# A change to a kernel

A Trainium2 kernel in raw Bass. Each change is traced through the code before it is run; then its result is given, and at the end why.

## The inputs

From the reference program:

~~~python
kernel_name = 'mk_xattn_ffn_d1_seqx_r8_ee8f6a'
~~~

The reference program's inputs, by name, type and shape:

~~~text
x: float32 [4, 256, 128]
ctx_1024: float32 [4, 256, 128]
L0_xattn_Wq: float32 [128, 128]
L0_xattn_bq: float32 [128]
L0_xattn_Wk: float32 [128, 128]
L0_xattn_bk: float32 [128]
L0_xattn_Wv: float32 [128, 128]
L0_xattn_bv: float32 [128]
L0_xattn_Er: float32 [256, 8]
L0_ffn_gate: float32 [128, 8]
L0_ffn_W1: float32 [8, 128, 256]
L0_ffn_b1: float32 [8, 256]
L0_ffn_W2: float32 [8, 256, 128]
L0_ffn_b2: float32 [8, 128]
~~~

## The kernel

This version passes the check below. Parts that the changes do not touch are left out, as marked.

~~~python
from contextlib import ExitStack
import numpy as np
from concourse import mybir
F32 = mybir.dt.float32
BF16 = mybir.dt.bfloat16
ALU = mybir.AluOpType
ACT = mybir.ActivationFunctionType
AX = mybir.AxisListType
B, S, D, H, DH = 4, 256, 128, 16, 8
E, HID = 8, 256
P = 128
TILES = B * S // P
ROWS = 8
GROUPS = 4
BLOCK = ROWS * GROUPS
BLOCKS = B * S // BLOCK
PER_BATCH = S // BLOCK
PER_TILE = P // BLOCK
CHUNKS = 2 * E
K_ROWS = ROWS * DH + ROWS
ER_W = S + BLOCK
MASKED = -1e30
EPS = 1e-5
SCALE = float(DH) ** -0.5
TIE = 1.2e-38
HT_BUFS = 3
def shape_constants():
    part = np.arange(P)
    row_mask = (part[:, None] % ROWS == np.arange(ROWS)).astype(np.float32)
    head_mask = (part[:, None] // DH == np.arange(H)).astype(np.float32)
    mask_rows = (np.arange(ROWS)[:, None] == np.tile(np.arange(ROWS), H)).astype(np.float32)
    mask_er = np.where(np.arange(ER_W)[None, :] - np.arange(ROWS)[:, None] >= S, MASKED, 0.0).astype(np.float32)
    i, j = np.meshgrid(np.arange(E), np.arange(E), indexing="ij")
    tie = np.broadcast_to(np.where(j < i, TIE, 0.0).astype(np.float32).reshape(1, E * E), (P, E * E))
    wide = np.concatenate([np.eye(P, dtype=np.float32), row_mask, head_mask, tie], axis=1)
    return {"const_wide": np.ascontiguousarray(wide), "const_rows": mask_rows, "const_er": mask_er}
ORDER = [(0, k) for k in range(PER_TILE)]
for _b in range(B - 1):
    for _i in range(PER_TILE):
        ORDER += [(_b, PER_BATCH - 1 - _i), (_b + 1, _i)]
ORDER += [(B - 1, PER_BATCH - 1 - _i) for _i in range(PER_TILE)]
TILE_OF = [2 * b + k // PER_TILE for b, k in ORDER]
FIRST_BLOCK = [TILE_OF.index(u) for u in range(TILES)]
LAST_BLOCK = [max(n for n in range(BLOCKS) if TILE_OF[n] == u) for u in range(TILES)]
JOBS = [[0]] + [[2 * j - 1, 2 * j] for j in range(1, B)] + [[TILES - 1]]
def units_of(n):
    keys = BLOCK * (ORDER[n][1] + 1)
    return [(c, c * P, min(P, keys - c * P)) for c in range((keys + P - 1) // P)]
FFN_AFTER = [8 * b + 19 for b in range(B - 2)]
UNITS_BEFORE = [0]
for _n in range(BLOCKS):
    UNITS_BEFORE.append(UNITS_BEFORE[-1] + len(units_of(_n)))
KV, LN_T, Q, Q_T, ROWS_0, ROWS_1, ROWS_2, ROWS_3 = range(8)
VALUES_T, LN2_T, GATE, GATE_T = range(4)
LAG = 2
VW = 32
WARM = (12, 1, 3, 3, 7, 0, 2)
PREP_AT = {n: [] for n in range(BLOCKS)}
for _n, _steps in enumerate([[(0, ROWS_2), (0, ROWS_3)], [(1, KV)], [(1, LN_T), (1, Q)], [(1, Q_T)],
                             [(1, ROWS_0), (1, ROWS_1)], [(1, ROWS_2)], [(1, ROWS_3), (2, KV)],
                             [(2, LN_T)], [(2, Q)], [(2, Q_T)], [(2, ROWS_0)], [(2, ROWS_1)]]):
    PREP_AT[_n] = _steps
for _i, _step in enumerate([(2, ROWS_2), (2, ROWS_3), (3, KV), (3, LN_T), (3, Q), (3, Q_T), (3, ROWS_0),
                            (3, ROWS_1), (3, ROWS_2), (3, ROWS_3)]):
    PREP_AT[12 + _i] = [_step]
TILE_AT = {n: [] for n in range(BLOCKS)}
for _j, _tiles in enumerate(JOBS[:-1]):
    for _u in _tiles:
        TILE_AT[8 * _j + (6 if _u % 2 or _j == B - 1 else 7)].append((_j, VALUES_T, _u))
    for _step in (LN2_T, GATE, GATE_T):
        _n = 8 * _j + 7 + _step - (_j == B - 1)
        if _n < BLOCKS:
            TILE_AT[_n].append((_j, _step, None))
def tile_count(j, step, u=None):
    before = sum(len(tiles) + 3 for tiles in JOBS[:j])
    return before + (JOBS[j].index(u) + 1 if step == VALUES_T else len(JOBS[j]) + step)
def build(nc, t):
    ctx = ExitStack()
    with ctx:
        def sb(name, shape, dt=F32):
            return ctx.enter_context(nc.sbuf_tensor(name, shape, dt))
        def ps(name, shape, dt=F32):
            return ctx.enter_context(nc.psum_tensor(name, shape, dt))
        def sem(name):
            return ctx.enter_context(nc.semaphore(name))
# ... lines 86 to 115 left out
        qT = sb("qT", [D, 2, P])
        q_expand = sb("q_expand", [P, 2, H, ROWS * DH])
        q_rows = sb("q_rows", [K_ROWS, 2, 2, P // ROWS, H, ROWS])
        q_heads = sb("q_heads", [D, 2, 2, P // ROWS, H, ROWS])
# ... lines 120 to 179 left out
        prep_done = sem("prep_done")
        prep_copied = sem("prep_copied")
        rows_copied = sem("rows_copied")
        expanded0 = sem("expanded0")
        expanded = sem("expanded")
        odd_copied = sem("odd_copied")
        heads0_ready = sem("heads0_ready")
        heads1_ready = sem("heads1_ready")
        scores_done = sem("scores_done")
        max_ready = sem("max_ready")
        exp_done = sem("exp_done")
        turned = sem("turned")
        turned_copied = sem("turned_copied")
        pv_done = sem("pv_done")
# ... lines 194 to 201 left out
        tile_copied = sem("tile_copied")
        top_ready = sem("top_ready")
        gate_exp_ready = sem("gate_exp_ready")
        gates_ready = sem("gates_ready")
# ... lines 206 to 212 left out
        def _(sp):
            x_in = t["x"].rearrange("b (s p) d -> p (b s) d", p=P)
            out = t["out"].rearrange("b (s p) d -> p (b s) d", p=P)
            sp.dma_start(x_sb[:, 0:2, :], x_in[:, 0:2, :]).then_inc(x_loaded, 16)
            sp.dma_start(ctxT[:, 0:S], t["ctxT"][:, 0:S]).then_inc(kv_loaded, 16)
            sp.dma_start(wqT[:, :], t["wqT"]).then_inc(wq_loaded, 16)
            sp.dma_start(er_shift[0:ROWS * DH, :], t["er_rows"]).then_inc(er_loaded, 16)
            sp.dma_start(er_shift[ROWS * DH:K_ROWS, :], t["const_er"]).then_inc(er_loaded, 16)
            sp.dma_start(x_sb[:, 2:TILES, :], x_in[:, 2:TILES, :]).then_inc(rest_loaded, 16)
            sp.dma_start(ctxT[:, S:B * S], t["ctxT"][:, S:B * S]).then_inc(rest_loaded, 16)
            sp.dma_start(w1[:, :, :], t["w1"].rearrange("e d h -> d e h")).then_inc(ffn_loaded, 16)
            sp.dma_start(w2[:, :, :], t["w2"].rearrange("e (c p) d -> p (e c) d", p=P)).then_inc(ffn_loaded, 16)
            sp.dma_start(b1_col[:, :], t["b1T"]).then_inc(ffn_loaded, 16)
            sp.dma_start(b2_sb[:, :], t["b2"]).then_inc(ffn_loaded, 16)
            sp.dma_start(gate_sb[:, :], t["gate"]).then_inc(ffn_loaded, 16)
            for b in range(B):
                sp.wait_ge(added, E * (b + 1))
                sp.dma_start(out[:, 2 * b:2 * b + 2, :], x1[:, 2 * b:2 * b + 2, :]).then_inc(stored, 16)
            sp.wait_ge(stored, 16 * B)
        @block.gpsimd
        def _(pool):
            pool.memset(zeros[:, :], 0.0).then_inc(zeroed, 1)
            pool.memset(minus_half[:, :], -0.5).then_inc(filled, 1)
            pool.memset(v_one[:, :, :, DH:DH + 1], 1.0).then_inc(filled, 1)
            pool.memset(v_one[:, :, :, DH + 1:VW], 0.0).then_inc(filled, 1)
            pool.wait_ge(filled, 3)
            pool.wait_ge(var_ready, 1)
            pool.tensor_tensor(rstd[:, 0:2], var_eps[:, 0:2], minus_half[:, 0:2], ALU.pow).then_inc(rstd_ready, 1)
            pool.memset(probsT[:, 0, :, :], 0.0).then_inc(filled, 1)
            pool.memset(probsT[:, 2, :, :], 0.0).then_inc(filled, 1)
            def expand(u):
                s = u % 2
                if s == 0 or u == 1:
                    pool.wait_ge(prep_copied, 4 * (u // 2) + Q + 1)
                if u >= 2:
                    pool.wait_ge(prep_done, 8 * (u // 2 - 1) + (ROWS_1 if s == 0 else ROWS_3) + 1)
                pool.tensor_tensor(
                    q_expand[:, s, :, :].rearrange("p h (r d) -> p h r d", r=ROWS),
                    q_sb[:, s, :].rearrange("p (h d) -> p h d", h=H).unsqueeze(2).to_broadcast([P, H, ROWS, DH]),
                    row_mask.unsqueeze(1).unsqueeze(3).to_broadcast([P, H, ROWS, DH]),
                    ALU.mult).then_inc(expanded, 1)
            def heads1(b):
                pool.wait_ge(prep_copied, 4 * b + Q_T + 1)
                if b >= 2:
                    pool.wait_ge(scores_done, LAST_BLOCK[2 * (b - 2) + 1] + 1)
                pool.tensor_tensor(
                    q_heads[:, b % 2, 1, :, :, :],
                    qT[:, 1, :].rearrange("p (g r) -> p g r", r=ROWS).unsqueeze(2).to_broadcast([P, P // ROWS, H, ROWS]),
                    head_mask.unsqueeze(1).unsqueeze(3).to_broadcast([P, P // ROWS, H, ROWS]),
                    ALU.mult).then_inc(heads1_ready, 1)
            def power(j):
                pool.wait_ge(var2_ready, j + 1)
                w = len(JOBS[j])
                pool.tensor_tensor(rstd2[:, 0:w], var_eps2[:, 0:w], minus_half[:, 0:w], ALU.pow
                                   ).then_inc(rstd2_ready, 1)
            pool.wait_ge(const_loaded, 16)
            expand(1)
            heads1(0)
            pool.wait_ge(var_ready, 2)
            pool.tensor_tensor(rstd[:, 2:TILES], var_eps[:, 2:TILES], minus_half[:, 2:TILES], ALU.pow
                               ).then_inc(rstd_ready, 1)
            for b in range(1, B):
                expand(2 * b)
                expand(2 * b + 1)
                heads1(b)
                power(b - 1)
            power(B - 1)
            power(B)
        @block.tensor
        def _(pe):
            def prep(b, step):
                out_ps = prep_bank(b, step)
                if step == KV:
                    pe.wait_ge(kv_loaded, 48)
                    if b > 0:
                        pe.wait_ge(rows_copied, 4 * b)
                        pe.wait_ge(rest_loaded, 32)
                    pe.matmul(out_ps[:, 0:S], wkT[:, :], ctxT[:, b * S:(b + 1) * S], start=True, stop=True)
                    for s in range(2):
                        out = out_ps[:, S + s * P:S + (s + 1) * P]
                        mm = pe.matmul(out, ctxT[:, b * S + s * P:b * S + (s + 1) * P], wvT[:, :],
                                       start=True, stop=True)
                elif step == LN_T:
                    if b > 0:
                        pe.wait_ge(prep_copied, 4 * b + LN_T)
                    else:
                        pe.wait_ge(const_loaded, 16)
                    pe.wait_ge(xn_ready, 2 * b + 2)
                    for s in range(2):
                        mm = pe.transpose(out_ps[:, s * P:(s + 1) * P], xn[:, 2 * b + s, :], ident)
                elif step == Q:
                    pe.wait_ge(prep_copied, 4 * b + Q)
                    pe.wait_ge(wq_loaded, 16)
                    for s in range(2):
                        out = out_ps[:, s * P:(s + 1) * P]
                        mm = pe.matmul(out, xnT[:, s * P:(s + 1) * P], wqT[:, :], start=True, stop=True)
                elif step == Q_T:
                    pe.wait_ge(prep_copied, 4 * b + Q_T)
                    for s in range(2):
                        mm = pe.transpose(out_ps[:, s * P:(s + 1) * P], q_sb[:, s, :], ident)
                else:
                    i = step - ROWS_0
                    s = i // 2
                    if b > 0 and i > 0:
                        pe.wait_ge(rows_copied, 4 * b + i)
                    else:
                        pe.wait_ge(prep_copied, 4 * b + (KV + 1 if i else 4))
                    if b == 0 and s == 0:
                        pe.wait_ge(expanded0, 1)
                    else:
                        pe.wait_ge(expanded, 2 * b + s)
                    for j in range(4):
                        h = 8 * (i % 2) + 2 * j
                        pair = q_expand[:, s, h:h + 2, :].rearrange("p h c -> p (h c)")
                        mm = pe.transpose(out_ps[:, j * P:(j + 1) * P], pair, ident)
                mm.then_inc(prep_done, 1)
            def scores(n):
                b, k = ORDER[n]
                s = k // PER_TILE
                if n == FIRST_BLOCK[2 * b + s]:
                    pe.wait_ge(rows_copied, 4 * b + 2 * s + 2)
                    pe.wait_ge(prep_copied, 4 * b + KV + 1)
                    if n == 0:
                        pe.wait_ge(odd_copied, 2)
                        pe.wait_ge(heads0_ready, 1)
                    elif s == 0:
                        pe.wait_ge(heads0_ready, b + 2)
                    else:
                        pe.wait_ge(heads1_ready, b + 1)
                if n == 1:
                    pe.wait_ge(heads0_ready, 2)
                if n == 0:
                    pe.wait_ge(er_loaded, 32)
                    pe.wait_ge(mask_loaded, 16)
                if n >= 2:
                    pe.wait_ge(exp_done, n - 1)
                if n > FFN_AFTER[0]:
                    ffns = sum(n > at for at in FFN_AFTER)
                    pe.wait_ge(relu_done, E * ffns)
                    pe.wait_ge(added, E * ffns)
                keys = BLOCK * (k + 1)
                for g in range(GROUPS):
                    row0 = BLOCK * k + ROWS * g
                    seen = row0 + ROWS
                    group = (row0 - P * s) // ROWS
                    pe.matmul(sc[n % 2][:, g, 0:keys],
                              q_rows[:, b % 2, s, group, :, :].rearrange("p h r -> p (h r)"),
                              er_shift[:, S - 1 - row0:S - 1 - row0 + keys],
                              start=True, stop=False, skip_group_check=True)
                    mm = pe.matmul(sc[n % 2][:, g, 0:seen],
                                   q_heads[:, b % 2, s, group, :, :].rearrange("p h r -> p (h r)"),
                                   kT[:, b, 0:seen], start=False, stop=True, skip_group_check=True)
                mm.then_inc(scores_done, 1)
            def turn(n):
                pe.wait_ge(exp_done, n + 1)
                for c, key0, keys in units_of(n):
                    unit = UNITS_BEFORE[n] + c
                    if unit >= 2:
                        pe.wait_ge(turned_copied, unit - 1)
                    for g in range(GROUPS):
                        mm = pe.transpose(pt[unit % 2][0:keys, g * P:(g + 1) * P],
                                          probs[:, n % 3, g, key0:key0 + keys], ident)
                    mm.then_inc(turned, 1)
            def values(u):
                b, s = divmod(u, 2)
                pe.wait_ge(turned_copied, UNITS_BEFORE[LAST_BLOCK[u] + 1])
                if u == 0:
                    pe.wait_ge(filled, 5)
                elif s or u == TILES - 1:
                    pe.wait_ge(tile_copied, 3 * ((u + 1) // 2))
                else:
                    pe.wait_ge(pv_copied, u)
                pe.wait_ge(prep_copied, 4 * b + KV + 1)
                for m in range(H // 4):
                    for c in range(s + 1):
                        for q in range(4):
                            mm = pe.matmul(tile_ps[VW * q:VW * (q + 1), P * m:P * (m + 1)],
                                           v_one[:, 2 * b + c, 4 * m + q, :], probsT[:, s + c, 4 * m + q, :],
                                           start=(c == 0), stop=(c == s), tile_position=(0, VW * q))
                mm.then_inc(pv_done, 1)
            def tile(j, step, u):
                last = JOBS[j][-1]
                if step == VALUES_T:
                    pe.wait_ge(pv_copied, last + 1)
                    if u > JOBS[j][0]:
                        pe.wait_ge(pv_used, u)
                    for m in range(H // 4):
                        mm = pe.transpose(tile_ps[:, P * m:P * (m + 1)], pv_sb[:, u % 2, m, :], ident)
                elif step == LN2_T:
                    pe.wait_ge(pv_used, last + 1)
                    pe.wait_ge(xn2_ready, j + 1)
                    for i in range(len(JOBS[j])):
                        mm = pe.transpose(tile_ps[:, P * i:P * (i + 1)], xn2[:, i, :], ident)
                elif step == GATE:
                    pe.wait_ge(tile_copied, 3 * j + 1)
                    pe.wait_ge(ffn_loaded, 80)
                    for i, u in enumerate(JOBS[j]):
                        mm = pe.matmul(tile_ps[:, E * i:E * (i + 1)], xn2T[:, u, :], gate_sb[:, :],
                                       start=True, stop=True)
                else:
                    pe.wait_ge(tile_copied, 3 * j + 2)
                    pe.wait_ge(gates_ready, j + 1)
                    for i, u in enumerate(JOBS[j]):
                        mm = pe.transpose(tile_ps[0:E, P * i:P * (i + 1)], gates[:, u, :], ident)
                mm.then_inc(tile_done, 1)
            def bias2(b):
                pe.wait_ge(tile_copied, 3 * (b + 2))
                pe.wait_ge(added, E * b)
                for s in range(2):
                    mm = pe.matmul(o_ps[1][:, s, :], gatesT[:, 2 * b + s, :], b2_sb[:, :],
                                   start=True, stop=True)
                mm.then_inc(bias2_done, 1)
            def hidden(b, e):
                i = E * b + e
                if e == 0:
                    pe.wait_ge(tile_copied, 3 * (b + 1) + 1)
                    if b < len(FFN_AFTER):
                        pe.wait_ge(exp_done, FFN_AFTER[b])
                if i >= 2:
                    pe.wait_ge(relu_done, i - 1)
                tok = xn2T[:, 2 * b:2 * b + 2, :].rearrange("p t n -> p (t n)")
                for c in range(2):
                    mm = pe.matmul(h_ps[i % 2][:, c, :], w1[:, e, P * c:P * (c + 1)], tok, start=True, stop=True)
                mm.then_inc(h_done, 1)
            def expert(b, e):
                i = E * b + e
                pe.wait_ge(relu_done, i + 1)
                if e == 0:
                    pe.wait_ge(exp_done, min(FFN_AFTER[b] + 1 if b < len(FFN_AFTER) else BLOCKS, BLOCKS))
                if e == 1:
                    pe.wait_ge(bias2_added, b + 1)
                if i >= 2:
                    pe.wait_ge(added, i - 1)
                for s in range(2):
                    for c in range(2):
                        mm = pe.matmul(o_ps[i % 2][:, s, :], hT[:, i % HT_BUFS, c, s * P:(s + 1) * P],
                                       w2[:, 2 * e + c, :], start=(c == 0), stop=(c == 1))
                mm.then_inc(expert_done, 1)
            def ffn(b):
                hidden(b, 0)
                hidden(b, 1)
                expert(b, 0)
                bias2(b)
                for e in range(1, E):
                    if e + 1 < E:
                        hidden(b, e + 1)
                    expert(b, e)
            def keep_clock(count):
                for _ in range(count):
                    pe.matmul(sc[0][:, 0:2, :].rearrange("p g n -> p (g n)"), zeros[:, 0:P], zeros[:, P:],
                              start=True, stop=True)
            pe.wait_ge(zeroed, 1)
            keep_clock(WARM[0])
            for step in range(ROWS_2):
                prep(0, step)
                keep_clock(WARM[1 + step])
            for n in range(BLOCKS):
                scores(n)
                for b, step in PREP_AT[n]:
                    prep(b, step)
                for job_step in TILE_AT[n]:
                    tile(*job_step)
                if n >= LAG:
                    turn(n - LAG)
                if n - LAG in LAST_BLOCK:
                    values(LAST_BLOCK.index(n - LAG))
                if n in FFN_AFTER:
                    ffn(FFN_AFTER.index(n))
            b = B - 2
            turn(BLOCKS - 2)
            tile(B - 1, GATE, None)
            hidden(b, 0)
            turn(BLOCKS - 1)
            hidden(b, 1)
            tile(B - 1, GATE_T, None)
            expert(b, 0)
            bias2(b)
            hidden(b, 2)
            values(TILES - 1)
            expert(b, 1)
            for e, step in ((3, VALUES_T), (4, LN2_T), (5, GATE), (6, GATE_T)):
                hidden(b, e)
                tile(B, step, TILES - 1)
                expert(b, e - 1)
            hidden(b, 7)
            expert(b, 6)
            hidden(b + 1, 0)
            expert(b, 7)
            hidden(b + 1, 1)
            expert(b + 1, 0)
            bias2(b + 1)
            for e in range(1, E):
# ... lines 505 to 508 left out
        def _(act):
# ... lines 510 to 515 left out
            act.dma_start(q_rows[ROWS * DH:K_ROWS, :, :, :, :, :].rearrange("p a s g h r -> p (a s g) (h r)"),
                          t["const_rows"].unsqueeze(1).to_broadcast([ROWS, 4 * P // ROWS, P])
                          ).then_inc(mask_loaded, 16)
            def rows_out(b, i):
                act.wait_ge(prep_done, 8 * b + ROWS_0 + i + 1)
                s, h0 = i // 2, 8 * (i % 2)
                src = prep_bank(b, ROWS_0 + i)[:, :].rearrange("p (j g r) -> p j g r", j=4, r=ROWS)
                dst = q_rows[:, b % 2, s, :, h0:h0 + 8, :].rearrange("p g (j o) r -> p o j g r", o=2)
                last = act.activation(dst[0:64, 0, :, :, :], src[0:64, :, :, :], ACT.Copy)
                if b or s:
                    last = act.activation(dst[0:64, 1, :, :, :], src[64:128, :, :, :], ACT.Copy)
                last.then_inc(rows_copied, 1)
            def exponents(n):
                act.wait_ge(max_ready, n + 1)
                if n >= 3:
                    act.wait_ge(turned, UNITS_BEFORE[n - 2])
                keys = BLOCK * (ORDER[n][1] + 1)
                for g in range(GROUPS):
                    last = act.activation(probs[:, n % 3, g, 0:keys], sc[n % 2][:, g, 0:keys], ACT.Exp,
                                          bias=neg_max[:, n % 4, g:g + 1])
                last.then_inc(exp_done, 1)
            def values_out(u):
                act.wait_ge(pv_done, u + 1)
                act.activation(pv_sb[:, u % 2, :, :].rearrange("p m n -> p (m n)"), tile_ps[:, :], ACT.Copy
                               ).then_inc(pv_copied, 1)
            def gate_exponents(j):
                act.wait_ge(top_ready, j + 1)
                for i in range(len(JOBS[j])):
                    last = act.activation(gate_exp[:, i, :], logits[:, i, :], ACT.Exp, bias=neg_top[:, i:i + 1],
                                          accum_out=gate_sum[:, i:i + 1])
                last.then_inc(gate_exp_ready, 1)
            def relu(b, e):
                i = E * b + e
                act.wait_ge(h_done, i + 1)
                if i >= HT_BUFS:
                    act.wait_ge(expert_done, i - HT_BUFS + 1)
                if i == 0:
                    act.wait_ge(ffn_loaded, 80)
                for c in range(2):
                    last = act.activation(hT[:, i % HT_BUFS, c, :], h_ps[i % 2][:, c, :], ACT.Relu,
                                          bias=b1_col[:, 2 * e + c:2 * e + c + 1])
                last.then_inc(relu_done, 1)
            rows_out(0, 0)
            rows_out(0, 1)
            for n in range(BLOCKS):
                if n - LAG - 1 in LAST_BLOCK:
                    values_out(LAST_BLOCK.index(n - LAG - 1))
                exponents(n)
                for b, step in PREP_AT[n]:
                    if step >= ROWS_0:
                        rows_out(b, step - ROWS_0)
                for j, step, u in TILE_AT[n]:
                    if step == GATE:
                        gate_exponents(j)
                if n in FFN_AFTER:
                    for e in range(E):
                        relu(FFN_AFTER.index(n), e)
            b = B - 2
            gate_exponents(B - 1)
            for e in range(3):
                relu(b, e)
            values_out(TILES - 1)
            for e in range(3, 6):
                relu(b, e)
            gate_exponents(B)
            for e in range(6, E):
                relu(b, e)
            for e in range(E):
                relu(b + 1, e)
        @block.vector
        def _(dve):
            chain = [0]
            def link(ins):
                chain[0] += 1
                ins.then_inc(dve_chain, 1)
                dve.wait_ge(dve_chain, chain[0])
            def prep_out(b, step):
                dve.wait_ge(prep_done, 8 * b + step + 1)
                src = prep_bank(b, step)
                if step == LN_T:
                    dve.tensor_copy(xnT[:, :], src[:, 0:S]).then_inc(prep_copied, 1)
                elif step == KV:
                    dve.tensor_scalar(kT[:, b, :], src[:, 0:S], bk_col[:, 0:1], None, ALU.add)
                    bv = bv_all[:, :].rearrange("p (h d) -> p h d", h=H).unsqueeze(1).to_broadcast([P, 2, H, DH])
                    dve.tensor_tensor(v_one[:, 2 * b:2 * b + 2, :, 0:DH],
                                      src[:, S:2 * S].rearrange("p (s h d) -> p s h d", s=2, h=H),
                                      bv, ALU.add).then_inc(prep_copied, 1)
                elif step == Q:
                    dve.scalar_tensor_tensor(out=q_sb[:, :, :], in0=src[:, 0:S].rearrange("p (s d) -> p s d", s=2),
                                             scalar=SCALE, in1=bq_scaled[:, :].unsqueeze(1).to_broadcast([P, 2, D]),
                                             op0=ALU.mult, op1=ALU.add).then_inc(prep_copied, 1)
                elif step == Q_T:
                    if b:
                        dve.wait_ge(heads1_ready, b)
                    dve.tensor_copy(qT[:, :, :].rearrange("p s n -> p (s n)"), src[:, 0:S]
                                    ).then_inc(prep_copied, 1)
            def expand0():
                dve.wait_ge(prep_copied, Q + 1)
                dve.tensor_tensor(
                    q_expand[:, 0, :, :].rearrange("p h (r d) -> p h r d", r=ROWS),
                    q_sb[:, 0, :].rearrange("p (h d) -> p h d", h=H).unsqueeze(2).to_broadcast([P, H, ROWS, DH]),
                    row_mask.unsqueeze(1).unsqueeze(3).to_broadcast([P, H, ROWS, DH]),
                    ALU.mult).then_inc(expanded0, 1)
            def odd_rows(i):
                dve.wait_ge(prep_done, ROWS_0 + i + 1)
                src = prep_bank(0, ROWS_0 + i)[:, :].rearrange("p (j g r) -> p j g r", j=4, r=ROWS)
                dst = q_rows[:, 0, 0, :, 8 * i:8 * i + 8, :].rearrange("p g (j o) r -> p o j g r", o=2)
                dve.tensor_copy(dst[0:64, 1, :, :, :], src[64:128, :, :, :]).then_inc(odd_copied, 1)
            def heads0(b, g0=0, g1=P // ROWS):
                dve.wait_ge(prep_copied, 4 * b + 4)
                dve.tensor_tensor(
                    q_heads[:, b % 2, 0, g0:g1, :, :],
                    qT[:, 0, ROWS * g0:ROWS * g1].rearrange("p (g r) -> p g r", r=ROWS).unsqueeze(2)
                    .to_broadcast([P, g1 - g0, H, ROWS]),
                    head_mask.unsqueeze(1).unsqueeze(3).to_broadcast([P, g1 - g0, H, ROWS]),
                    ALU.mult).then_inc(heads0_ready, 1)
            def maxima(n):
                dve.wait_ge(scores_done, n + 1)
                keys = BLOCK * (ORDER[n][1] + 1)
                dve.tensor_reduce(neg_max[:, n % 4, :], sc[n % 2][:, :, 0:keys], AX.X, ALU.max,
                                  negate=True).then_inc(max_ready, 1)
            def turned_out(n):
                k = ORDER[n][1]
                u = TILE_OF[n]
                if u >= 2 and n == FIRST_BLOCK[u]:
                    dve.wait_ge(pv_done, u - 1)
                q0 = BLOCK * (k % PER_TILE)
                for c, key0, keys in units_of(n):
                    unit = UNITS_BEFORE[n] + c
                    dve.wait_ge(turned, unit + 1)
                    if n == 0:
                        dve.wait_ge(filled, 5)
                    dst = probsT[0:keys, k // PER_TILE + c, :, q0:q0 + BLOCK]
                    dve.tensor_copy(dst.rearrange("p h (g r) -> p g h r", g=GROUPS),
                                    pt[unit % 2][0:keys, :].rearrange("p (g h r) -> p g h r", g=GROUPS, h=H)
                                    ).then_inc(turned_copied, 1)
            def residual(j, u):
# ... lines 653 to 655 left out
                dve.tensor_tensor(attn[:, :, :], pv[:, :, 0:DH],
                                  inv_sum[:, :].unsqueeze(2).to_broadcast([P, H, DH]), ALU.mult).then_inc(pv_used, 1)
                dve.wait_ge(pv_used, u + 1)
                link(dve.tensor_tensor(x1[:, u, :], attn[:, :, :].rearrange("p h d -> p (h d)"), x_sb[:, u, :],
# ... lines 660 to 662 left out
                if u == JOBS[j][-1]:
                    dve.tensor_scalar(var_eps2[:, 0:i + 1], mean_var2[:, 0:i + 1, 1], EPS, None, ALU.add
                                      ).then_inc(var2_ready, 1)
            def norm2(j):
                dve.wait_ge(rstd2_ready, j + 1)
                if j:
                    dve.wait_ge(tile_done, tile_count(j - 1, LN2_T))
                for i, u in enumerate(JOBS[j]):
                    last = dve.tensor_scalar(xn2[:, i, :], x1[:, u, :], mean_var2[:, i, 0:1], rstd2[:, i:i + 1],
                                             ALU.subtract, ALU.mult)
                last.then_inc(xn2_ready, 1)
            def tile_out(j, step, u):
                dve.wait_ge(tile_done, tile_count(j, step, u))
                u0, w = JOBS[j][0], len(JOBS[j])
                if step == VALUES_T:
                    residual(j, u)
                elif step == LN2_T:
                    dve.tensor_copy(xn2T[:, u0:u0 + w, :].rearrange("p t n -> p (t n)"), tile_ps[:, 0:w * P]
                                    ).then_inc(tile_copied, 1)
                elif step == GATE:
                    dve.tensor_copy(logits[:, 0:w, :].rearrange("p t e -> p (t e)"), tile_ps[:, 0:w * E]
                                    ).then_inc(tile_copied, 1)
                    dve.wait_ge(tile_copied, 3 * j + 2)
                    for i in range(w):
                        last = dve.max(sorted8[:, i, :], logits[:, i, :])
                    link(last)
                    dve.tensor_scalar(neg_top[:, 0:w], sorted8[:, 0:w, 0], -1.0, None, ALU.mult
                                      ).then_inc(top_ready, 1)
                else:
                    dve.tensor_copy(gatesT[:, u0:u0 + w, :].rearrange("p t n -> p (t n)"), tile_ps[0:E, 0:w * P]
                                    ).then_inc(tile_copied, 1)
            def add_bias2(b):
                dve.wait_ge(bias2_done, b + 1)
                dve.wait_ge(added, E * b + 1)
                dve.tensor_tensor(x1[:, 2 * b:2 * b + 2, :], o_ps[1], x1[:, 2 * b:2 * b + 2, :], ALU.add
                                  ).then_inc(bias2_added, 1)
            def pick(j):
                u0, w = JOBS[j][0], len(JOBS[j])
                square = [P, w, E, E]
                link(dve.tensor_tensor(diff[:, 0:w], logits[:, 0:w, :].unsqueeze(2).to_broadcast(square),
                                       logits[:, 0:w, :].unsqueeze(3).to_broadcast(square), ALU.subtract))
                link(dve.scalar_tensor_tensor(out=above[:, 0:w], in0=diff[:, 0:w], scalar=-1.0,
                                              in1=tie_tri.unsqueeze(1).to_broadcast(square),
                                              op0=ALU.mult, op1=ALU.is_lt))
                link(dve.tensor_reduce(rank[:, 0:w, :], above[:, 0:w], AX.X, ALU.add))
                dve.wait_ge(gate_exp_ready, j + 1)
                for i in range(w):
                    dve.scalar_tensor_tensor(out=picked[:, i, :], in0=rank[:, i, :], scalar=2.0,
                                             in1=gate_exp[:, i, :], op0=ALU.is_lt, op1=ALU.mult,
                                             accum_out=picked_sum[:, i:i + 1])
                link(dve.reciprocal(inv_gate_sum[:, 0:w], gate_sum[:, 0:w]))
                link(dve.tensor_tensor(denom[:, 0:w], picked_sum[:, 0:w], inv_gate_sum[:, 0:w], ALU.mult))
                link(dve.tensor_scalar(guarded[:, 0:w], denom[:, 0:w], 1e-12, None, ALU.max))
                link(dve.reciprocal(inv_denom[:, 0:w], guarded[:, 0:w]))
                for i in range(w):
                    last = dve.tensor_scalar(gates[:, u0 + i, :], picked[:, i, :], inv_gate_sum[:, i:i + 1],
                                             inv_denom[:, i:i + 1], ALU.mult, ALU.mult)
                last.then_inc(gates_ready, 1)
            def add_expert(b, e):
                i = E * b + e
                dve.wait_ge(expert_done, i + 1)
                if e == 0:
                    dve.wait_ge(gates_ready, b + 2)
                elif e == 1:
                    dve.wait_ge(bias2_added, b + 1)
                else:
                    dve.wait_ge(added, i)
                for s in range(2):
                    u = 2 * b + s
                    last = dve.scalar_tensor_tensor(out=x1[:, u, :], in0=o_ps[i % 2][:, s, :],
                                                    scalar=gates[:, u, e:e + 1], in1=x1[:, u, :],
                                                    op0=ALU.mult, op1=ALU.add)
                last.then_inc(added, 1)
            def variances(u0, u1):
                for u in range(u0, u1):
# ... lines 738 to 742 left out
                dve.tensor_scalar(var_eps[:, u0:u1], mean_var[:, u0:u1, 1], EPS, None, ALU.add
                                  ).then_inc(var_ready, 1)
            def norm1(u0, u1):
                for u in range(u0, u1):
                    dve.tensor_scalar(xn[:, u, :], x_sb[:, u, :], mean_var[:, u, 0:1], rstd[:, u:u + 1],
                                      ALU.subtract, ALU.mult).then_inc(xn_ready, 1)
            dve.wait_ge(x_loaded, 16)
            variances(0, 2)
# ... lines 751 to 753 left out
            prep_out(0, KV)
            dve.tensor_scalar(bq_scaled[:, :], bq_all[:, :], SCALE, None, ALU.mult).then_inc(bq_ready, 1)
            prep_out(0, LN_T)
            dve.wait_ge(bq_ready, 1)
            prep_out(0, Q)
            dve.wait_ge(const_loaded, 16)
            expand0()
            prep_out(0, Q_T)
            heads0(0, 0, GROUPS)
            odd_rows(0)
            odd_rows(1)
            heads0(0, GROUPS, P // ROWS)
            for n in range(BLOCKS):
                for j, step, u in TILE_AT[n]:
                    if step == LN2_T:
                        norm2(j)
                    elif step == GATE_T:
                        pick(j)
                maxima(n)
                if n == 0:
                    dve.wait_ge(rest_loaded, 32)
                    variances(2, TILES)
                if n == 1:
                    dve.wait_ge(rstd_ready, 2)
                    norm1(2, 4)
                for b, step in PREP_AT[min(n + 1, BLOCKS - 1)]:
                    if step == LN_T and b > 1:
                        norm1(2 * b, 2 * b + 2)
                for b, step in PREP_AT[n]:
                    if step < ROWS_0:
                        prep_out(b, step)
                    elif step == ROWS_0:
                        heads0(b)
                for job_step in TILE_AT[n]:
                    tile_out(*job_step)
                if n >= LAG:
                    turned_out(n - LAG)
                if n in FFN_AFTER:
                    b = FFN_AFTER.index(n)
                    add_expert(b, 0)
                    add_bias2(b)
                    for e in range(1, E):
                        add_expert(b, e)
            b = B - 2
            last = TILES - 1
            turned_out(BLOCKS - 2)
            tile_out(B - 1, GATE, None)
            turned_out(BLOCKS - 1)
            pick(B - 1)
            tile_out(B - 1, GATE_T, None)
            add_expert(b, 0)
            add_bias2(b)
            add_expert(b, 1)
            tile_out(B, VALUES_T, last)
            norm2(B)
            add_expert(b, 2)
            tile_out(B, LN2_T, last)
            add_expert(b, 3)
            tile_out(B, GATE, last)
            add_expert(b, 4)
            pick(B)
            tile_out(B, GATE_T, last)
            add_expert(b, 5)
            add_expert(b, 6)
            add_expert(b, 7)
            add_expert(b + 1, 0)
            add_bias2(b + 1)
            for e in range(1, E):
                add_expert(b + 1, e)
def kernel(x, ctx_1024, L0_xattn_Wq, L0_xattn_bq, L0_xattn_Wk, L0_xattn_bk, L0_xattn_Wv, L0_xattn_bv,
# ... lines 824 to 846 left out
    t = {k: nc.dram_tensor("in_" + k, v.shape, mybir.dt.from_np(v.dtype), kind="ExternalInput").ap()
         for k, v in arrays.items()}
    t["out"] = nc.dram_tensor("out", (B, S, D), F32, kind="ExternalOutput").ap()
# ... lines 850 to 853 left out
~~~

## The check

Each version is built for the chip and then run in the instruction-level simulator with its race detector on. The run must end, and the outputs must be finite and agree with the reference within bounds. A version can fail by a data race, a semaphore race, a deadlock, NaN or inf, wrong values, a read of memory that it has not written, or a refusal by the build. The simulator fills memory that was never written with NaN and refuses most reads of bytes that still belong to an earlier tile.

## Change 1, to the kernel above

~~~diff
--- before.py
+++ after.py
@@ -34,43 +34,31 @@
     tie = np.broadcast_to(np.where(j < i, TIE, 0.0).astype(np.float32).reshape(1, E * E), (P, E * E))
     wide = np.concatenate([np.eye(P, dtype=np.float32), row_mask, head_mask, tie], axis=1)
     return {"const_wide": np.ascontiguousarray(wide), "const_rows": mask_rows, "const_er": mask_er}
-ORDER = [(0, k) for k in range(PER_TILE)]
-for _b in range(B - 1):
-    for _i in range(PER_TILE):
-        ORDER += [(_b, PER_BATCH - 1 - _i), (_b + 1, _i)]
-ORDER += [(B - 1, PER_BATCH - 1 - _i) for _i in range(PER_TILE)]
+MIXED = [0, 7, 1, 6, 2, 5, 3, 4]
+ORDER = [(0, k) for k in (0, 1, 7, 2, 6, 3, 5, 4)] + [(b, k) for b in range(1, B) for k in MIXED]
 TILE_OF = [2 * b + k // PER_TILE for b, k in ORDER]
 FIRST_BLOCK = [TILE_OF.index(u) for u in range(TILES)]
 LAST_BLOCK = [max(n for n in range(BLOCKS) if TILE_OF[n] == u) for u in range(TILES)]
-JOBS = [[0]] + [[2 * j - 1, 2 * j] for j in range(1, B)] + [[TILES - 1]]
+JOBS = [[2 * b, 2 * b + 1] for b in range(B)]
 def units_of(n):
     keys = BLOCK * (ORDER[n][1] + 1)
     return [(c, c * P, min(P, keys - c * P)) for c in range((keys + P - 1) // P)]
-FFN_AFTER = [8 * b + 19 for b in range(B - 2)]
+LAG = 1
+FFN_AFTER = [8 * b + 11 + 2 * LAG for b in range(B - 2)]
 UNITS_BEFORE = [0]
 for _n in range(BLOCKS):
     UNITS_BEFORE.append(UNITS_BEFORE[-1] + len(units_of(_n)))
 KV, LN_T, Q, Q_T, ROWS_0, ROWS_1, ROWS_2, ROWS_3 = range(8)
 VALUES_T, LN2_T, GATE, GATE_T = range(4)
-LAG = 2
 VW = 32
 WARM = (12, 1, 3, 3, 7, 0, 2)
-PREP_AT = {n: [] for n in range(BLOCKS)}
-for _n, _steps in enumerate([[(0, ROWS_2), (0, ROWS_3)], [(1, KV)], [(1, LN_T), (1, Q)], [(1, Q_T)],
-                             [(1, ROWS_0), (1, ROWS_1)], [(1, ROWS_2)], [(1, ROWS_3), (2, KV)],
-                             [(2, LN_T)], [(2, Q)], [(2, Q_T)], [(2, ROWS_0)], [(2, ROWS_1)]]):
-    PREP_AT[_n] = _steps
-for _i, _step in enumerate([(2, ROWS_2), (2, ROWS_3), (3, KV), (3, LN_T), (3, Q), (3, Q_T), (3, ROWS_0),
-                            (3, ROWS_1), (3, ROWS_2), (3, ROWS_3)]):
-    PREP_AT[12 + _i] = [_step]
-TILE_AT = {n: [] for n in range(BLOCKS)}
-for _j, _tiles in enumerate(JOBS[:-1]):
-    for _u in _tiles:
-        TILE_AT[8 * _j + (6 if _u % 2 or _j == B - 1 else 7)].append((_j, VALUES_T, _u))
-    for _step in (LN2_T, GATE, GATE_T):
-        _n = 8 * _j + 7 + _step - (_j == B - 1)
-        if _n < BLOCKS:
-            TILE_AT[_n].append((_j, _step, None))
+PREP_AT = [[(n // PER_BATCH + 1, n % PER_BATCH)] if n // PER_BATCH + 1 < B else [] for n in range(BLOCKS)]
+TILE_AT = [[] for n in range(BLOCKS)]
+for _j in range(B - 1):
+    _n = PER_BATCH * (_j + 1) + LAG
+    for _i, _job_step in enumerate([(_j, VALUES_T, 2 * _j), (_j, VALUES_T, 2 * _j + 1), (_j, LN2_T, None),
+                                    (_j, GATE, None), (_j, GATE_T, None)]):
+        TILE_AT[_n + _i].append(_job_step)
 def tile_count(j, step, u=None):
     before = sum(len(tiles) + 3 for tiles in JOBS[:j])
     return before + (JOBS[j].index(u) + 1 if step == VALUES_T else len(JOBS[j]) + step)
@@ -253,8 +241,6 @@
                     ALU.mult).then_inc(expanded, 1)
             def heads1(b):
                 pool.wait_ge(prep_copied, 4 * b + Q_T + 1)
-                if b >= 2:
-                    pool.wait_ge(scores_done, LAST_BLOCK[2 * (b - 2) + 1] + 1)
                 pool.tensor_tensor(
                     q_heads[:, b % 2, 1, :, :, :],
                     qT[:, 1, :].rearrange("p (g r) -> p g r", r=ROWS).unsqueeze(2).to_broadcast([P, P // ROWS, H, ROWS]),
@@ -277,7 +263,6 @@
                 heads1(b)
                 power(b - 1)
             power(B - 1)
-            power(B)
         @block.tensor
         def _(pe):
             def prep(b, step):
@@ -378,8 +363,8 @@
                 pe.wait_ge(turned_copied, UNITS_BEFORE[LAST_BLOCK[u] + 1])
                 if u == 0:
                     pe.wait_ge(filled, 5)
-                elif s or u == TILES - 1:
-                    pe.wait_ge(tile_copied, 3 * ((u + 1) // 2))
+                elif s == 0:
+                    pe.wait_ge(tile_copied, 3 * b)
                 else:
                     pe.wait_ge(pv_copied, u)
                 pe.wait_ge(prep_copied, 4 * b + KV + 1)
@@ -416,7 +401,7 @@
                         mm = pe.transpose(tile_ps[0:E, P * i:P * (i + 1)], gates[:, u, :], ident)
                 mm.then_inc(tile_done, 1)
             def bias2(b):
-                pe.wait_ge(tile_copied, 3 * (b + 2))
+                pe.wait_ge(tile_copied, 3 * (b + 1))
                 pe.wait_ge(added, E * b)
                 for s in range(2):
                     mm = pe.matmul(o_ps[1][:, s, :], gatesT[:, 2 * b + s, :], b2_sb[:, :],
@@ -425,7 +410,7 @@
             def hidden(b, e):
                 i = E * b + e
                 if e == 0:
-                    pe.wait_ge(tile_copied, 3 * (b + 1) + 1)
+                    pe.wait_ge(tile_copied, 3 * b + 1)
                     if b < len(FFN_AFTER):
                         pe.wait_ge(exp_done, FFN_AFTER[b])
                 if i >= 2:
@@ -468,6 +453,9 @@
                 keep_clock(WARM[1 + step])
             for n in range(BLOCKS):
                 scores(n)
+                if n == 0:
+                    prep(0, ROWS_2)
+                    prep(0, ROWS_3)
                 for b, step in PREP_AT[n]:
                     prep(b, step)
                 for job_step in TILE_AT[n]:
@@ -479,20 +467,19 @@
                 if n in FFN_AFTER:
                     ffn(FFN_AFTER.index(n))
             b = B - 2
-            turn(BLOCKS - 2)
-            tile(B - 1, GATE, None)
+            for n in range(BLOCKS - LAG, BLOCKS):
+                turn(n)
+                if n == LAST_BLOCK[TILES - 2]:
+                    values(TILES - 2)
             hidden(b, 0)
-            turn(BLOCKS - 1)
             hidden(b, 1)
-            tile(B - 1, GATE_T, None)
+            values(TILES - 1)
             expert(b, 0)
             bias2(b)
-            hidden(b, 2)
-            values(TILES - 1)
-            expert(b, 1)
-            for e, step in ((3, VALUES_T), (4, LN2_T), (5, GATE), (6, GATE_T)):
+            for e, step, u in ((2, VALUES_T, TILES - 2), (3, VALUES_T, TILES - 1), (4, LN2_T, None),
+                               (5, GATE, None), (6, GATE_T, None)):
                 hidden(b, e)
-                tile(B, step, TILES - 1)
+                tile(B - 1, step, u)
                 expert(b, e - 1)
             hidden(b, 7)
             expert(b, 6)
@@ -561,6 +548,9 @@
                 if n - LAG - 1 in LAST_BLOCK:
                     values_out(LAST_BLOCK.index(n - LAG - 1))
                 exponents(n)
+                if n == 0:
+                    rows_out(0, 2)
+                    rows_out(0, 3)
                 for b, step in PREP_AT[n]:
                     if step >= ROWS_0:
                         rows_out(b, step - ROWS_0)
@@ -571,13 +561,14 @@
                     for e in range(E):
                         relu(FFN_AFTER.index(n), e)
             b = B - 2
+            if LAG == 2:
+                values_out(TILES - 2)
+            relu(b, 0)
+            relu(b, 1)
+            values_out(TILES - 1)
+            for e in range(2, 6):
+                relu(b, e)
             gate_exponents(B - 1)
-            for e in range(3):
-                relu(b, e)
-            values_out(TILES - 1)
-            for e in range(3, 6):
-                relu(b, e)
-            gate_exponents(B)
             for e in range(6, E):
                 relu(b, e)
             for e in range(E):
@@ -722,7 +713,7 @@
                 i = E * b + e
                 dve.wait_ge(expert_done, i + 1)
                 if e == 0:
-                    dve.wait_ge(gates_ready, b + 2)
+                    dve.wait_ge(gates_ready, b + 1)
                 elif e == 1:
                     dve.wait_ge(bias2_added, b + 1)
                 else:
@@ -776,9 +767,8 @@
                 if n == 1:
                     dve.wait_ge(rstd_ready, 2)
                     norm1(2, 4)
-                for b, step in PREP_AT[min(n + 1, BLOCKS - 1)]:
-                    if step == LN_T and b > 1:
-                        norm1(2 * b, 2 * b + 2)
+                if n % PER_BATCH == PER_BATCH - 2 and n // PER_BATCH + 2 < B:
+                    norm1(2 * (n // PER_BATCH + 2), 2 * (n // PER_BATCH + 3))
                 for b, step in PREP_AT[n]:
                     if step < ROWS_0:
                         prep_out(b, step)
@@ -794,25 +784,22 @@
                     add_bias2(b)
                     for e in range(1, E):
                         add_expert(b, e)
-            b = B - 2
-            last = TILES - 1
-            turned_out(BLOCKS - 2)
-            tile_out(B - 1, GATE, None)
-            turned_out(BLOCKS - 1)
-            pick(B - 1)
-            tile_out(B - 1, GATE_T, None)
+            b, j = B - 2, B - 1
+            for n in range(BLOCKS - LAG, BLOCKS):
+                turned_out(n)
             add_expert(b, 0)
             add_bias2(b)
+            tile_out(j, VALUES_T, TILES - 2)
             add_expert(b, 1)
-            tile_out(B, VALUES_T, last)
-            norm2(B)
+            tile_out(j, VALUES_T, TILES - 1)
+            norm2(j)
             add_expert(b, 2)
-            tile_out(B, LN2_T, last)
+            tile_out(j, LN2_T, None)
             add_expert(b, 3)
-            tile_out(B, GATE, last)
+            tile_out(j, GATE, None)
             add_expert(b, 4)
-            pick(B)
-            tile_out(B, GATE_T, last)
+            pick(j)
+            tile_out(j, GATE_T, None)
             add_expert(b, 5)
             add_expert(b, 6)
             add_expert(b, 7)
~~~

### Trace

1. Hunks in order.
 - ORDER is interleaved inside a batch. JOBS become four pairs, LAG falls from 2 to 1, and FFN_AFTER, PREP_AT and TILE_AT are rebuilt.
 - Pool: `heads1` loses its `scores_done` wait (q_heads), and `power(B)` goes.
 - PE: waits change in `values` (tile_ps, tile_copied), `bias2` and `hidden` (tile_copied). ROWS_2 and ROWS_3 of batch 0 move to an explicit n == 0 branch. The tail order changes for turn, values and tile.
 - ACT: `rows_out(0, 2)` and `rows_out(0, 3)` move likewise. The tail of values_out, relu and gate_exponents changes, with `values_out(TILES - 2)` under `if LAG == 2`.
 - DVE: the gates_ready count, the norm1 placement and the tail change.

2. Tables. Batch 0 occupies n=0..7 with k=0,1,7,2,6,3,5,4. Batch b≥1 occupies 8b..8b+7 with k=0,7,1,6,2,5,3,4. With PER_TILE = 4, FIRST_BLOCK begins 0,2,8,9. LAST_BLOCK is 5,7,14,15,22,23,30,31. FFN_AFTER is [13, 21]. TILE_AT holds job 0 at n=9..13, job 1 at 17..21 and job 2 at 25..29. Job 3 is in the tail.

3. Does `heads1(2)` overwrite q_heads slot (0, 1) while batch 0 scores still read it? It waits `prep_copied >= 4 * b + Q_T + 1` = 12. That copy waits for the prep_done of (2, Q_T), which PE issues at n=11, after the batch 0 scores (n≤7). The Trainium skill (TensorE page) says matmuls complete in program order, so those reads are finished. The removed wait is covered, and b=3 works the same way: Q_T is at n=19, and batch 1 ends at 15.

4. Preps of batch 0 and 1. At n=0 PE issues scores(0), ROWS_2, ROWS_3, then (1, KV), which waits `rows_copied >= 4`. ACT runs exponents(0), then rows_out(0,2) and rows_out(0,3), reaching 4. Exponents(0) needs only max_ready 1, which DVE gives from scores_done 1. At n=2 (k=7) scores wait rows_copied 4 and heads1_ready 1, both supplied. `prep_bank` is left out, so its bank mapping is not judged.

5. norm1. norm1(2,4) at n=1 precedes the (1, LN_T) copy. At n=6 the condition gives norm1(4,6), and at n=14 norm1(6,8), before LN_T at 9 and 17. PE waits xn_ready 6 and 8. The counts match.

6. Pool order. power(0) waits var2_ready 1, produced by the second VALUES_T output at n=10. Then expand(4) needs prep_copied 11 (Q of batch 2, n=10), and PE needs it at n=12. DVE's norm2(0) at n=11 takes rstd2_ready 1. No circle here. power(3) is the last, matching four jobs.

7. FFN in the loop. ffn(0) at n=13 follows GATE_T of job 0; bias2 needs tile_copied 3, which DVE reaches at n=13 before add_expert. The hidden waits are exp_done 13 and tile_copied 1; expert waits exp_done 14. ACT runs exponents(13) before its relus. scores(14) waits relu_done 8 and added 8. The parity of FFN_AFTER stays odd (13 and 21, formerly 19 and 27), so whichever sc buffer h_ps and o_ps share is freed as before. The declarations are left out.

8. probsT and tile_ps reuse in the loop. values(2) at n=15 waits `tile_copied` 3, complete with n=13's GATE_T output. values(1) at n=8 waits pv_copied 1, and ACT does values_out(0) at n=7. values(3) at n=16 waits pv_copied 3, and ACT does values_out(2) at n=16 before exponents(16). turned_out at FIRST_BLOCK[u] waits pv_done u-1, freeing slots used by u-2. These are ordered.

9. Does every tile get its values_out? In the loop ACT tests `if n - LAG - 1 in LAST_BLOCK`, that is n-2.
 - u=0: n=7. u=1: n=9. u=2: n=16. u=3: n=17. u=4: n=24. u=5: n=25.
 - u=6 has LAST_BLOCK 30, so it needs n=32, but the loop ends at n=31, where n-2 = 29.
 - In the tail `if LAG == 2: values_out(TILES - 2)` is false, since LAG is 1. Only `values_out(TILES - 1)` follows.
 So values_out(6) is never issued. pv_copied receives six increments before values_out(7).

10. Who waits for the missing one? PE issues values(6) in the loop at n=31, since n-LAG = 30. It waits tile_copied 9, met by job 2 at n=29, so pv_done reaches 7. In the PE tail: turn(31) waits exp_done 32, which is met. The test `n == LAST_BLOCK[TILES - 2]` is 31 == 30, false. hidden(2,0) and hidden(2,1) follow, then values(7). For u=7, s=1, so the branch is `pe.wait_ge(pv_copied, u)`, which is pv_copied ≥ 7.

11. Could anything supply it? pv_copied is incremented only in `values_out`. ACT's tail runs relu(2,0) and relu(2,1), then values_out(7), which begins `act.wait_ge(pv_done, u + 1)`, pv_done ≥ 8. The eighth increment comes from values(7) on PE. PE therefore waits at 6 for 7 while ACT waits at 7 for 8. DVE, after turned_out(31), waits in add_expert(2,0) for expert_done 17, which PE issues only after values(7). SP waits for added 24. The cycle is closed and does not depend on timing. The omitted ACT lines 510 to 515 precede the mask load and the function definitions, so they cannot reasonably hold this late copy.

12. Remaining places. The tail hidden(2,0) has no exp wait of its own, but turn(31) already waited exp_done 32, so both score buffers are free. `residual` and `variances` are partly left out and not judged.

13. Weighing. Through block 31 the printed waits order the moved accesses, and no earlier race shows. The missing copy of tile 6 is certain on every schedule: pv_copied stays at 6 and pv_done at 7. The forecast is a stall in the tail, with PE, ACT, DVE and SP all waiting and the run never ending.

Verdict before the run: it deadlocks (chance of passing: 3 in 100).

### Result

The version deadlocked.

~~~text
DeadlockException: Deadlock detected!
simulate(): machine quiescent with 7 timeline(s) still parked — deadlock:
  Core 0: PE waits for ACT, ACT waits for PE.
  Core 0: PE is stuck at I-1348 (EventSemaphore, just before kernel.py:374): pv_copied (Sem130) is 6 and must be >= 7. ACT I-1891 (Activation, kernel.py:526) would add 1, but ACT is stuck at it.
  Core 0: ACT is stuck at I-1891 (Activation, kernel.py:526): pv_done (Sem129) is 7 and must be >= 8. PE I-1380 (Matmult, kernel.py:374) would add 1, but comes 32 instructions after I-1348, where PE is stuck.
  Core 0: DVE is stuck at I-2454 (EventSemaphore, just before kernel.py:723): expert_done (Sem144) is 16 and must be >= 17. PE I-1387 (Matmult, kernel.py:433) would add 1, but comes 37 instructions after I-1348, where PE is stuck; 15 more instructions would add to it.
  Core 0: SP is stuck at I-69 (DMACopy, kernel.py:218): added (Sem145) is 16 and must be >= 24. DVE I-2456 (TensorScalarPtr, kernel.py:723) would add 1, but comes 2 instructions after I-2454, where DVE is stuck; 15 more instructions would add to it.
  Core 0: PL is stuck at I-119 (TensorTensor, kernel.py:252): var2_ready (Sem132) is 3 and must be >= 4. DVE I-2486 (TensorScalarPtr, kernel.py:655) would add 1, but comes 18 instructions after I-2454, where DVE is stuck.
~~~

## Trying a fix

Steps 9 to 11 found this fault: `values_out(6)` is never issued with LAG 1. The message agrees: PE needs `pv_copied` at 7 but it is 6, while ACT needs `pv_done` at 8 but it is 7. The tail copy must lose its LAG condition.

~~~diff
--- before.py
+++ after.py
@@ -562,6 +562,5 @@
                         relu(FFN_AFTER.index(n), e)
             b = B - 2
-            if LAG == 2:
-                values_out(TILES - 2)
+            values_out(TILES - 2)
             relu(b, 0)
             relu(b, 1)
~~~

PE issues `values(6)` at block 31, so ACT can copy tile 6 at once and raise `pv_copied` to 7. Then `values(7)` raises `pv_done` to 8, and the tail proceeds. The counts for `pv_used`, `xn2_ready`, `gates_ready` and `tile_copied` in job 3 also close. The remaining risk is a hidden race in a bank mapping or in left-out lines that the moved preps meet; the printed waits make that unlikely. Chance of passing: 89 in 100.

The patched version passed the check.

The run confirms that tile 6's copy, now issued whatever the lag, closes the tail, and no second fault showed. The patch cures the fault, adds no wait beyond those in `values_out`, and gives up no part of the change. The run does not test the moved preps and waits one by one, nor the patched tail with LAG at 2, and the patched version was not run on a chip. No other printed place needs the same mend.

## Why change 1 failed

The rule comes from the code: a wait needs increments that add up to the value it names, and `pv_copied` gets one per tile. Before the change the loop itself reached tile 6: its ORDER ended that tile at block 27, so with LAG at 2 the copy fell at n = 30. The cycle does not depend on timing, so a chip would hang too (not run); the Trainium skill's page on debugging hangs lists unsatisfiable waits among causes.

The trace in hindsight. Steps 9 to 11 decided it and hold. Step 13 lists the stalled queues without Pool, which the message shows waiting as well. Step 11's view of the left-out ACT lines was an inference; the message confirms it. Steps 4, 7 and 12 leave `prep_bank`, the buffer declarations and `residual` open. The patched version ran to its end without a reported race, so the simulator found no fault in those parts, which proves nothing certain about them on a chip.

To carry over. When a lag or block order changes in a software-pipelined kernel, list on each engine's loop and tail the index of every per-tile call, and check that each tile is issued exactly once, above all where the tail is guarded by a test on the lag.
